# A change to a kernel

A Trainium2 kernel in raw Bass. Each change is traced through the code before it is run; then its result is given, and at the end why.

## The kernel

This version passes the check below. Parts that the changes do not touch are left out, as marked.

~~~python
from contextlib import ExitStack
import concourse.bass as bass
from concourse import mybir
ALU = mybir.AluOpType
ACT = mybir.ActivationFunctionType
F32 = mybir.dt.float32
I32 = mybir.dt.int32
U32 = mybir.dt.uint32
AX_X = mybir.AxisListType.X
P = 128
LN_EPS = 1e-5
RMS_EPS = 1e-6
TOP_K = 2
def selective_scan_moe_kernel(nc, x, A_log, D, x_proj_T, dt_proj_T, dt_bias, router_logits,
                              expert_weights, expert_scale, router_scale, out):
    T, DM = x.shape
    NS = A_log.shape[1]
    R = dt_proj_T.shape[0]
    E = router_logits.shape[1]
    H = DM
    KB = DM // P
    CH = 512
    NC = T // CH
    LAST = NC - 1
    TB = CH // P
    UNITS = KB * NS
    SCAN_STEPS = NC * UNITS
    REGION = T + P
    TAG = DM
    WCOL = DM + 1
    ROW = DM + 1 + E
    PER_CHUNK = TOP_K * CH // P
    FULL = [0, 0] + [PER_CHUNK * c + 1 for c in range(1, LAST)]
    TILES = (TOP_K * T - E) // P + E
    FIRST_TILE = {b: FULL[b] for b in range(1, LAST)}
    FIRST_TILE[LAST] = FULL[LAST]
    QUOTA = {b: FULL[b + 1] - FULL[b] for b in range(1, LAST)}
    QUOTA[LAST] = TILES - FULL[LAST]
    QMAX = max(QUOTA.values())
    assert PER_CHUNK == KB * TB // 2 == 8 and len(FULL) == NC
    HG, BR, BRR, DAR, HTR, RING = 3, 8, 4, 2, 2, 4
    XTR, AUXR = 2, 8
    ctx = ExitStack()
    with ctx:
        def sb(name, shape, dt=F32):
            return ctx.enter_context(nc.sbuf_tensor(name, shape, dt))
        def sem(name):
            return ctx.enter_context(nc.semaphore(name))
        sorted_rows = nc.dram_tensor("sorted_rows", [E * REGION + P, ROW], F32).ap()
        b_rows = nc.dram_tensor("b_rows", [NC * NS, CH], F32).ap()
        ident = sb("ident", [P, P])
        before = sb("before", [P, P])
        ones = sb("ones", [P, P])
        wx = sb("wx", [P, KB, R])
        wcb = sb("wcb", [P, KB, 2 * NS])
        wdt = sb("wdt", [P, DM])
        bdt = sb("bdt", [P, KB])
        a_neg = sb("a_neg", [P, KB, NS])
        d_skip = sb("d_skip", [P, KB])
        d_row = sb("d_row", [P, DM])
        rscale = sb("rscale", [P, KB])
        wr = sb("wr", [P, KB, E])
# ... lines 63 to 70 left out
        x2T = u[:].rearrange("p t (k j) -> p t k j", j=P)
        x_in = sb("x_in", [P, TB, DM])
        xn = sb("xn", [P, TB, DM])
        x1 = sb("x1", [P, 2, TB, DM])
        cb = sb("cb", [2 * NS, CH])
        ct = sb("ct", [P, 2, TB, NS])
# ... lines 77 to 113 left out
        taken = sb("taken", [1, E])
        zero_e = sb("zero_e", [1, E])
        base_e = sb("base_e", [1, E])
        jrow = sb("jrow", [1, QMAX])
        w3, v3 = (dr[0:1, i * CH // 2:i * CH // 2 + QMAX * E].rearrange("p (q e) -> p q e", e=E) for i in range(2))
        e_f = sb("e_f", [1, QMAX])
        jt = sb("jt", [1, QMAX])
        t_row = sb("t_row", [1, TILES], I32)
        t_exp = sb("t_exp", [1, TILES], I32)
        w_gu = sb("w_gu", [P, 2, KB, 2 * H])
        w_down = sb("w_down", [P, KB, DM])
        assert LAST % 2 == 1 and CH == DM
        TWO = 36
        down_w = [w_down, delta[:, 0]]
        d_diag = w_gu[:, 1, 0, 0:DM].rearrange("p (k j) -> p k j", j=P)
        xt = sb("xt", [P, XTR, DM])
        aux = sb("aux", [P, AUXR, 2])
        xT = sb("xT", [P, 2, KB, P])
        act = sb("act", [P, 2, H // P, P])
        ysb = sb("ysb", [P, 2, DM])
        bank = [ctx.enter_context(nc.psum_tensor(f"bank{i}", [P, 512], F32)) for i in range(8)]
        da, hT = bank[0:DAR], bank[DAR:DAR + HTR]
        ring = bank[DAR + HTR:] + da + hT
        assert KB == 4 and H // P == KB and len(bank) - DAR - HTR == RING and DAR + HTR == TB
        S = {n: sem(n) for n in (
            "weights_in consts a_exp a_ready wr_ready d_diag x_in_done b_stored var_ready var2_ready "
            "var_eps_ready var2_eps_ready rstd_ready rstd2_ready stats_ready stats2_ready mean_sq_ready "
            "rms_ready xn_ready base_half base_ready z_ready exp_z_ready softplus_ready delta_ready du_ready "
            "da_ready dbu_ready scan_done state_saved hT_full acc_done scaled sums_done x1_stored x2_ready "
            "ex_in ex_ready rows_ready slots_ready rows_out chosen_ready vec_own tables pad_ready "
            "pads_placed added tag_ready down_half").split()}
        ring_free = [sem(f"ring_free{i}") for i in range(len(ring))]
# ... lines 146 to 148 left out
        w_gu_in = [sem(f"w_gu_in{i}") for i in range(2)]
        xt_in = [sem(f"xt_in{i}") for i in range(XTR)]
        aux_in = [sem(f"aux_in{i}") for i in range(AUXR)]
        block = ctx.enter_context(nc.Block())
        def wait(eng, name, count):
            if count > 0:
                eng.wait_ge(S[name], count)
        EPI = dict(dv_st=3, sp_x1=33, gp_r=14, ac_n=12, gp_rms=15, gp_tag=16, pe_x2=14, ac_x2=15, pe_lgT=19,
                   ac_lgT=23, pe_lg=24, dv_route=25, ac_ex=26, pe_rank=26, dv_place=28, dv_table=30, gp_rows=35, per=1)
        EPI_FIRST = dict(dv_st=3, sp_x1=33, gp_r=13, ac_n=10, gp_rms=14, gp_tag=15, pe_x2=11, ac_x2=12, pe_lgT=14,
                         ac_lgT=16, pe_lg=17, dv_route=18, ac_ex=19, pe_rank=19, dv_place=21, dv_table=22, gp_rows=28, per=2)
        EPI_END = dict(dv_st=3, sp_x1=10, gp_r=7, ac_n=7, gp_rms=7, gp_tag=8, pe_x2=8, ac_x2=8, pe_lgT=9,
                       ac_lgT=9, pe_lg=10, dv_route=10, ac_ex=10, pe_rank=11, dv_place=11, dv_table=12, gp_rows=12, per=TB)
        SP_XIN, DV_ST, GP_R, AC_XN, PE_U, AC_U = 54, 12, 24, 22, 29, 30
        PE_RK, AC_RK, PE_CB, AC_CB, PE_CT, AC_CT, SP_B = 37, 41, 42, 46, 47, 48, 47
        PE_Z, AC_Z, GP_DELTA, GP_BASE = 44, 45, 54, 42
        SP_AHEAD = 12
        PE_LAG, DV_LAG = 5, 6
        EARLY, PART, HALF, AC_SCALE, PE_SUM, DV_SUM = 2, 6, 2, 5, 7, 3
        DV_PART = PART * TB + 6
        PE_BASED, PE_BASE, AC_BASE = 2, 56, 57
        AC_AHEAD = 2
        PASSES = [2] * 2 * KB + [1] + [2] * KB
        PIECES, SLOT = len(PASSES), sum(PASSES)
        UP, ROWS_T, DOWN = KB, 2 * KB, 2 * KB + 1
        FIRST_SLOT = 2 * UNITS + 36
        ROWS_OUT = {b: 31 if b == 1 else 39 if b < LAST else 36 for b in FIRST_TILE}
        GP_ADD = 8
        def epilogue(st):
            c, s = divmod(st, UNITS)
            if c > NC:
                c, s = NC, s + (c - NC) * UNITS
            if c == 0:
                return None, s, EPI
            return c - 1, s, EPI_FIRST if c == 2 else EPI if c < NC else EPI_END
        def room(s):
            at = EPI
            passes = 4.3 - 1
            passes += 1.9 * (s - at["dv_st"] in range(TB)) + 1.9 * (s - DV_ST in range(TB))
            passes += 5.4 * (s == at["dv_route"]) + 4.4 * (s == at["dv_place"]) + 13.4 * (s == at["dv_table"])
            passes -= 1 * (s - at["pe_x2"] in range(TB)) + 2 * (s - at["pe_lgT"] in range(KB)) + 1.5 * (s == at["pe_rank"])
            passes -= 1 * (s in range(PE_U, PE_U + 2 * KB, 2)) + 2 * (s - PE_RK in range(KB)) + 2 * (s - PE_CB in range(KB))
            passes -= 2 * (s in range(PE_Z, PE_Z + 3 * KB, 3)) + 1 * (s == PE_CT) + 1 * (s == at["pe_lg"])
            return max(0.8, passes)
        def parts(st, first, per):
            return range(max(0, (st - first) * per), min(TB, (st - first + 1) * per))
        def prologue(st):
            c, s = divmod(st, UNITS)
            return (c + 1 if c < LAST else None), s
        def summed(q):
            c, i = divmod(q, UNITS)
            return i % TB < HALF and i // TB < states(c)
        def states(c):
            return NS - 1 if c < EARLY else PART if c == EARLY else 0
        def scales(q):
            c, i = divmod(q, UNITS)
            n, t = divmod(i, TB)
            before = sum(states(d) for d in range(c)) + min(n, states(c)) if c < NC else EARLY * (NS - 1) + PART
            return HALF * before + (min(t, HALF) if c < NC and n < states(c) else 0)
        def adds(q):
            return q - scales(q)
        def sums(c, n, t):
            return HALF * (sum(states(d) - 1 for d in range(c)) + n) + t + 1
        per_chunk = sum(room(s) for s in range(UNITS))
        piece_step = {(-1, ROWS_T): FIRST_SLOT - 3}
        st, held, begun = FIRST_SLOT, 0.0, 0
        for g in range(TILES + 1):
            for r in range(PIECES):
                while True:
                    more = room(st % UNITS) * PER_CHUNK * SLOT / per_chunk if st < SCAN_STEPS else SLOT * PER_CHUNK / UNITS
                    if begun < held + more:
                        break
                    held += more
                    st += 1
                piece_step[g, r] = st
                begun += PASSES[r]
        STEPS = st + 40
        pieces_at = {}
        for (g, r), st in piece_step.items():
            pieces_at.setdefault(st, []).append((g, r))
        gelu_step = [piece_step[g, UP - 1] + 1 for g in range(TILES)]
        gate_step = [max(gelu_step[g] + 2, piece_step[g, ROWS_T - 1] + 1) for g in range(TILES)]
        xT_step = [piece_step[g - 1, ROWS_T] + 1 for g in range(TILES)]
        y_step = [piece_step[g + 1, PIECES - 1] + 1 for g in range(TILES)]
        assert all(gate_step[g] < piece_step[g + 1, DOWN] for g in range(TILES))
        gelu_at, gate_at, xT_at, y_at = ({st: g for g, st in enumerate(steps)}
                                         for steps in (gelu_step, gate_step, xT_step, y_step))
        add_at = {st + GP_ADD: g for g, st in enumerate(y_step)}
        def batch_of(g):
            return max(b for b in FIRST_TILE if FIRST_TILE[b] <= g)
        def down_buffer(g):
            if g < TWO:
                return 0, g
            return g % 2, (g - TWO) // 2 + (TWO if g % 2 == 0 else 0)
        first_step = {b: (b + 1) * UNITS + ROWS_OUT[b] for b in FIRST_TILE}
        gate_up_at = {piece_step[g - 2, ROWS_T - 1] + 1 if g >= 2 else FIRST_SLOT - 10 + 4 * g: g for g in range(TILES)}
        rows_at = {}
        for g in range(TILES):
            asked = piece_step[g - 3, ROWS_T] + 1 if g >= 3 else 0
            rows_at[max(asked, first_step[batch_of(g)], max(rows_at, default=0) + 1)] = g
        down_at = {}
        for g in range(TILES):
            for half in range(2):
                if g == 0:
                    asked = FIRST_SLOT
                elif g <= TWO:
                    asked = piece_step[g, DOWN + KB // 2 * (half + 1) - 1] + 1
                else:
                    asked = piece_step[g - 1, PIECES - 1] + 2
                down_at.setdefault(asked, []).append((g, half))
        assert len(gate_up_at) == len(rows_at) == TILES
        def rows_sent(c):
            return 16 + (c + 1) * (TB * TOP_K * 16)
        turn = {}
        taken_at, rounds = [-STEPS] * RING, [0] * len(ring)
        def take_turn(st, until, *what):
            b = min(range(RING), key=lambda i: taken_at[i])
            assert taken_at[b] <= st, (what, st, taken_at)
            turn[what] = (b, rounds[b])
            taken_at[b] = until
            rounds[b] += 1
        head = [("d",)] + [("u", 0, k) for k in range(KB)] + [("rk", 0), ("cb", 0), ("z", 0, 0), ("z", 0, 1),
                                                                     ("b", 0), ("z", 0, 2), ("z", 0, 3), ("ct", 0)]
        for i, what in enumerate(head):
            take_turn(i - 2 * UNITS, i - 2 * UNITS, *what)
        for st in range(STEPS):
            if PE_SUM <= st and summed(st - PE_SUM) and (st - PE_SUM) % UNITS < TB:
                c, t = divmod(st - PE_SUM, UNITS)
                take_turn(st, (c + 1) * UNITS + DV_SUM + t if c < EARLY else c * UNITS + DV_PART + t, "y", c, t)
            c, s, at = epilogue(st)
            if c is not None:
                for t in parts(s, at["pe_x2"], at["per"]):
                    if c < LAST:
                        take_turn(st, st - s + at["ac_x2"] + t // at["per"], "x2", c, t)
                if s == at["pe_lgT"] and c < LAST:
                    take_turn(st, st - s + at["ac_lgT"], "lgT", c)
                if s == at["pe_lg"] and c < LAST:
                    take_turn(st, st - s + at["dv_route"], "lg", c)
                if s == at["pe_rank"] and c < LAST:
                    take_turn(st, st - s + at["dv_place"], "rank", c)
            c, s = prologue(st)
# ... lines 290 to 301 left out
            for g, r in pieces_at.get(st, ()):
                if r == 0 and g < TILES:
                    take_turn(st, gelu_step[g], "gate", g)
                if r == UP and g < TILES:
                    take_turn(st, gate_step[g], "up", g)
                if r == ROWS_T and g + 1 < TILES:
                    take_turn(st, xT_step[g + 1], "xT", g + 1)
                if r == DOWN and g > 0:
# ... lines 310 to 312 left out
        def ring_bank(*what):
            return ring[turn[what][0]]
        def free(*what):
            return ring_free[turn[what][0]]
        def full(eng, *what):
            b, n = turn[what]
            eng.wait_ge(ring_full[b], n + 1)
        def taken_away(eng, *what):
            b, n = turn[what]
            eng.wait_ge(ring_free[b], n + 1)
        def bases(c):
            return TB * (c - PE_BASED if c > PE_BASED else 0)
        def base_made(eng, c, t):
            if 1 <= c <= PE_BASED:
                taken_away(eng, "base", c, t)
            else:
                eng.wait_ge(S["base_ready"], bases(c) + t + 1)
        class Chain:
            def __init__(self, eng, name):
                self.eng, self.name, self.k = eng, name, 0
            def did(self, ins):
                self.k += 1
                ins.then_inc(S[self.name], 1)
            def so_far(self):
                wait(self.eng, self.name, self.k)
            def link(self, ins):
                self.did(ins)
                self.so_far()
        IDENT, CONSTS = 2, 4
        WEIGHTS = 10
        @block.sync
        def _(sp):
            def load_x(c):
                if c >= 1:
                    for t in range(TB):
                        base_made(sp, c - 1, t)
                sp.dma_start(x_in[:], x[c * CH:(c + 1) * CH, :].rearrange("(b p) d -> p b d", p=P))\
                  .then_inc(S["x_in_done"], 16)
# ... lines 351 to 367 left out
            sp.wait_ge(S["consts"], CONSTS)
            sp.dma_start(out[T:T + P, :], pad_rows[:, 0:DM]).then_inc(S["x1_stored"], 16)
            def store_x1(c):
                sp.wait_ge(S["acc_done"], adds((c + 1) * UNITS))
                if c <= EARLY:
                    for t in range(HALF):
                        taken_away(sp, "y", c, t)
                sp.dma_start(out[c * CH:(c + 1) * CH, :].rearrange("(b p) d -> p b d", p=P), x1[:, c % 2])\
                  .then_inc(S["x1_stored"], 16)
            def store_b(c):
                taken_away(sp, "cb", c)
                sp.dma_start(b_rows[c * NS:(c + 1) * NS, :], cb[NS:2 * NS, :]).then_inc(S["b_stored"], 16)
            def spread_b(m):
                sp.wait_ge(S["b_stored"], (m // NS + 1) * 16)
                wait(sp, "dbu_ready", (m - BRR + 1) * KB)
                sp.dma_start(brep[:, m % BRR], b_rows[m:m + 1, :].partition_broadcast(P)).then_inc(brep_in[m % BRR], 16)
            def load_gate_up(g):
                wait(sp, "tables", batch_of(g))
                if g == 1:
                    full(sp, "base", PE_BASED, TB - 1)
                if g >= 2:
                    full(sp, "up", g - 2)
                e = sp.value_load(t_exp[0:1, g:g + 1], min_val=0, max_val=E - 1)
                sp.dma_start(w_gu[:, g % 2], expert_weights[bass.ds(e, 1), :, :, 0:2 * H].rearrange("a p k w -> (a p) k w"))\
                  .then_inc(w_gu_in[g % 2], 16)
            def load_down(g, half):
                b, n = down_buffer(g)
                if g == TWO + 1:
                    sp.wait_ge(S["da_ready"], LAST * UNITS)
                    sp.wait_ge(S["du_ready"], LAST * KB)
                elif g >= 1:
                    before = g - 1 if g <= TWO else g - 2
                    if half:
                        full(sp, "o", before)
                    else:
                        sp.wait_ge(S["down_half"], before + 1)
                e = sp.value_load(t_exp[0:1, g:g + 1], min_val=0, max_val=E - 1)
                ks = slice(half * KB // 2, (half + 1) * KB // 2)
                sp.dma_start(down_w[b][:, ks], expert_weights[bass.ds(e, 1), :, ks, 2 * H:2 * H + DM].rearrange("a p k w -> (a p) k w"))\
                  .then_inc(w_down_in[b][half], 16)
            def load_rows(g):
                b = batch_of(g)
                wait(sp, "tables", b)
                sp.wait_ge(S["rows_out"], rows_sent(b))
                if b == LAST:
                    sp.wait_ge(S["pads_placed"], 16 * E)
                if g >= XTR:
                    full(sp, "xT", g - XTR)
                else:
                    full(sp, "y", EARLY, g)
                wait(sp, "added", (g - AUXR + 1) * 16)
                row = sp.value_load(t_row[0:1, g:g + 1], min_val=0, max_val=E * REGION)
                e = sp.value_load(t_exp[0:1, g:g + 1], min_val=0, max_val=E - 1)
                sp.dma_start(xt[:, g % XTR], sorted_rows[bass.ds(row, P), 0:DM]).then_inc(xt_in[g % XTR], 16)
                sp.dma_start(aux[:, g % AUXR, 0:1], sorted_rows[bass.ds(row, P), TAG:TAG + 1],
                             allow_slow_non_contiguous=True).then_inc(aux_in[g % AUXR], 16)
                sp.dma_start(aux[:, g % AUXR, 1:2], sorted_rows[bass.ds(row, P), bass.ds(e + WCOL, 1)],
                             allow_slow_non_contiguous=True).then_inc(aux_in[g % AUXR], 16)
            store_b(0)
            load_x(1)
            for m in range(1, SP_AHEAD // KB):
                spread_b(m)
            for st in range(STEPS):
                c, s, at = epilogue(st)
                if c is not None and s == at["sp_x1"]:
                    store_x1(c)
                if (m := st + SP_AHEAD) % KB == 0 and m < SCAN_STEPS:
                    spread_b(m // KB)
                c, s = prologue(st)
                if c is not None:
                    if s == SP_XIN and c < LAST:
                        load_x(c + 1)
                    if s == SP_B:
                        store_b(c)
                if st in rows_at:
                    load_rows(rows_at[st])
                if st in gate_up_at:
                    load_gate_up(gate_up_at[st])
                for g, half in down_at.get(st, ()):
                    load_down(g, half)
            sp.wait_ge(S["x1_stored"], 16 * (NC + 1))
        @block.gpsimd
        def _(gp):
            def inverse_root(which, signal, mid, ready, shifted, count):
                gp.wait_ge(S[signal], count)
                gp.tensor_scalar(nmr[:, which], mv[:, which, :, 0], -1.0, None, ALU.mult).then_inc(S[mid], 1)
                gp.tensor_scalar(var_eps[:, which], mv[:, which, :, 1], LN_EPS, None, ALU.add).then_inc(S[mid], 1)
                gp.wait_ge(S[mid], 2 * count)
                gp.tensor_tensor(rstd[:, which], var_eps[:, which], neg_half[:], ALU.pow).then_inc(S[ready], 1)
                gp.wait_ge(S[ready], count)
                gp.tensor_tensor(nmr[:, which], nmr[:, which], rstd[:, which], ALU.mult).then_inc(S[shifted], 1)
            def inverse_rms(c):
                own = Chain(gp, "mean_sq_ready")
                own.k = 3 * c
                gp.wait_ge(S["rstd2_ready"], c + 1)
                own.link(gp.tensor_tensor(mean_sq[:], rstd[:, 1], rstd[:, 1], ALU.mult))
                own.link(gp.tensor_tensor(mean_sq[:], mean_sq[:], mv[:, 1, :, 1], ALU.mult))
                own.link(gp.tensor_scalar(mean_sq[:], mean_sq[:], RMS_EPS, None, ALU.add))
                gp.tensor_tensor(rrms[:], mean_sq[:], neg_half[:], ALU.pow).then_inc(S["rms_ready"], 1)
            def tag_rows(c):
                gp.wait_ge(S["rows_out"], rows_sent(c - 1))
                gp.iota(rows[:, :, TAG:TAG + 1].bitcast(I32), pattern=[[P, TB], [0, 1]], base=c * CH,
                        channel_multiplier=1).then_inc(S["tag_ready"], 1)
            def send_rows(c, k):
                if k == 0:
                    gp.wait_ge(S["slots_ready"], c + 1)
                    gp.wait_ge(S["rows_ready"], c + 1)
                    gp.wait_ge(S["tag_ready"], c + 1)
                gp.indirect_dma_start(out=sorted_rows,
                                      out_offset=bass.IndirectOffsetOnAxis(ap=slot[:, k // TOP_K, k % TOP_K:k % TOP_K + 1], axis=0),
                                      in_=rows[:, k // TOP_K, :], in_offset=None).then_inc(S["rows_out"], 16)
            def drive(st):
# ... lines 480 to 486 left out
                if n == 0:
                    gp.wait_ge(S["du_ready"], c * KB + (k + 1))
                wait(gp, "scan_done", st - BR + 1)
                gp.tensor_tensor(dbu[:, st % BR], du[:, c % 2, k], brep[:, m % BRR], ALU.mult).then_inc(S["dbu_ready"], 1)
            def time_step(c, k):
                gp.wait_ge(S["softplus_ready"], c * KB + (k + 1))
                gp.tensor_tensor(delta[:, c % 2, k], delta[:, c % 2, k], zabs[:, k % 2], ALU.add).then_inc(S["delta_ready"], 1)
            def times_u(c, k):
                gp.wait_ge(S["delta_ready"], c * KB + (k + 1))
                gp.tensor_tensor(du[:, c % 2, k], delta[:, c % 2, k], u[:, k], ALU.mult).then_inc(S["du_ready"], 1)
            def skip(c, t):
                if t == 0:
                    gp.wait_ge(S["xn_ready"], (c + 1) * TB)
                    taken_away(gp, "d")
                    if c >= 2:
                        gp.wait_ge(S["x1_stored"], c * 16)
                        gp.wait_ge(S["x2_ready"], (c - 1) * TB)
                gp.tensor_tensor(x1[:, c % 2, t], xn[:, t], d_row[:], ALU.mult).then_inc(S["base_half"], 1)
            def residual(c, t):
                gp.wait_ge(S["base_half"], bases(c) + t + 1)
                gp.tensor_tensor(x1[:, c % 2, t], x1[:, c % 2, t], x_in[:, t], ALU.add).then_inc(S["base_ready"], 1)
            def add_tile(g):
                b = batch_of(g)
                gp.wait_ge(S["x1_stored"], 16 * (b + 2))
                taken_away(gp, "o", g)
                wait(gp, "added", g * 16)
                gp.indirect_dma_start(out=out, out_offset=bass.IndirectOffsetOnAxis(ap=aux[:, g % AUXR, 0:1].bitcast(I32), axis=0),
                                      in_=ysb[:, g % 2], in_offset=None, compute_op=ALU.add).then_inc(S["added"], 16)
# ... lines 515 to 539 left out
            assert own.k == CONSTS
            gp.dma_start(sorted_rows[E * REGION:E * REGION + P, :], pad_rows[:]).then_inc(S["rows_out"], 16)
            for t in range(TB):
                skip(0, t)
                residual(0, t)
            for st in range(STEPS):
# ... lines 546 to 548 left out
                if c is not None:
# ... lines 550 to 555 left out
                    if s in range(at["gp_rows"], at["gp_rows"] + TB * TOP_K):
                        send_rows(c, s - at["gp_rows"])
                    if c == LAST and s == at["gp_rows"] + TB * TOP_K:
                        gp.wait_ge(S["pad_ready"], 1)
                        for e in range(E):
                            gp.indirect_dma_start(out=sorted_rows,
                                                  out_offset=bass.IndirectOffsetOnAxis(ap=pad_slot[:, e:e + 1], axis=0),
                                                  in_=pad_rows[:], in_offset=None).then_inc(S["pads_placed"], 16)
                c, s = prologue(st)
# ... lines 565 to 574 left out
                if st in add_at:
                    add_tile(add_at[st])
            gp.wait_ge(S["added"], 16 * TILES)
        @block.scalar
        def _(ac):
            nc.scalar.preload_act_table_set("natural_log_exp_and_others")
            def norm_x(c, t):
                if t == 0:
                    ac.wait_ge(S["stats_ready"], c + 1)
                    if c >= 1:
                        base_made(ac, c - 1, TB - 1)
                nc.scalar.activation(xn[:, t], x_in[:, t], ACT.Identity, bias=nmr[:, 0, t:t + 1],
                                     scale=rstd[:, 0, t:t + 1]).then_inc(S["xn_ready"], 1)
            def copy_u(c, k):
                full(ac, "u", c, k)
                if k == 0:
                    wait(ac, "du_ready", c * KB)
                if k == 0 and c >= 2:
                    full(ac, "lgT", c - 2)
                nc.scalar.copy(u[:, k], ring_bank("u", c, k)[:]).then_inc(free("u", c, k), 1)
            def copy_base(c, t):
                full(ac, "base", c, t)
                if t == 0 and c >= 2:
                    ac.wait_ge(S["x1_stored"], c * 16)
                nc.scalar.copy(x1[:, c % 2, t], ring_bank("base", c, t)[:]).then_inc(free("base", c, t), 1)
            def copy_rank(c):
                full(ac, "rk", c)
                wait(ac, "tables", c - 2)
                nc.scalar.copy(dr[:], ring_bank("rk", c)[:]).then_inc(free("rk", c), 1)
            def copy_cb(c):
                full(ac, "cb", c)
                wait(ac, "b_stored", c * 16)
                nc.scalar.copy(cb[:], ring_bank("cb", c)[0:2 * NS, :]).then_inc(free("cb", c), 1)
            def copy_ct(c):
                full(ac, "ct", c)
                wait(ac, "acc_done", adds(max(0, c - 1) * UNITS))
                nc.scalar.copy(ct[:, c % 2].rearrange("p b n -> p (b n)"), ring_bank("ct", c)[:, 0:TB * NS])\
                  .then_inc(free("ct", c), 1)
            def softplus_1(c, k):
                full(ac, "z", c, k)
                wait(ac, "delta_ready", c * KB + (k - 1))
                if k == 0:
                    wait(ac, "da_ready", (c - 1) * UNITS)
                    if c >= 2:
                        full(ac, "lg", c - 2)
                nc.scalar.activation(zabs[:, k % 2], ring_bank("z", c, k)[:], ACT.Abs, bias=bdt[:, k:k + 1])\
                  .then_inc(S["z_ready"], 1)
# ... lines 622 to 625 left out
            def softplus_2(c, k):
                ac.wait_ge(S["exp_z_ready"], c * KB + (k + 1))
                nc.scalar.activation(zabs[:, k % 2], zabs[:, k % 2], ACT.Ln, bias=1.0).then_inc(S["softplus_ready"], 1)
            def decay(st):
                c, i = divmod(st, UNITS)
                n, k = divmod(i, KB)
                if n == 0:
                    ac.wait_ge(S["delta_ready"], c * KB + (k + 1))
                wait(ac, "scan_done", st - DAR + 1)
                nc.scalar.activation(da[st % DAR][:], delta[:, c % 2, k], ACT.Exp, scale=a_neg[:, k, n:n + 1])\
                  .then_inc(S["da_ready"], 1)
            def scale(q):
                c, i = divmod(q, UNITS)
                n, t = divmod(i, TB)
                ac.wait_ge(S["hT_full"], q + 1)
                if n == 0:
                    taken_away(ac, "ct", c)
                    if c >= 1:
                        full(ac, "y", c - 1, t)
                else:
                    ac.wait_ge(S["sums_done"], sums(c, n - 1, t))
                nc.scalar.activation(xt[:, t], hT[q % HTR][:], ACT.Copy, scale=ct[:, c % 2, t, n:n + 1]).then_inc(S["scaled"], 1)
            def save_states(m):
                ac.wait_ge(S["scan_done"], (m + 1) * KB)
                nc.scalar.copy(state[:, m % NS, :], h[:, m % HG, :, CH - 1]).then_inc(S["state_saved"], 1)
            def norm_x1(c, t):
                if t == 0:
                    ac.wait_ge(S["stats2_ready"], c + 1)
                    ac.wait_ge(S["rows_out"], rows_sent(c - 1))
                nc.scalar.activation(rows[:, t, 0:DM], x1[:, c % 2, t], ACT.Identity, bias=nmr[:, 1, t:t + 1],
                                     scale=rstd[:, 1, t:t + 1]).then_inc(S["x2_ready"], 1)
            def copy_x2T(c, t):
                full(ac, "x2", c, t)
                if t == 0:
                    ac.wait_ge(S["du_ready"], min(c + 2, NC) * KB)
                nc.scalar.copy(x2T[:, t].rearrange("p k t -> p (k t)"), ring_bank("x2", c, t)[:]).then_inc(free("x2", c, t), 1)
            def copy_lgT(c):
                full(ac, "lgT", c)
                ac.wait_ge(S["delta_ready"], min(c + 2, NC) * KB)
                nc.scalar.copy(lgT, ring_bank("lgT", c)[0:E, :]).then_inc(free("lgT", c), 1)
            def exps(c):
                ac.wait_ge(S["ex_in"], c + 1)
                nc.scalar.activation(ex[:], ex[:], ACT.Exp).then_inc(S["ex_ready"], 1)
            def copy_xT(g):
                full(ac, "xT", g)
                if g >= 2:
                    full(ac, "up", g - 2)
                nc.scalar.copy(xT[:, g % 2].rearrange("p k t -> p (k t)"), ring_bank("xT", g)[:]).then_inc(free("xT", g), 1)
            def gelu(g):
                nc.scalar.preload_act_table_set("gelu_apprx_tanh_and_others")
# ... lines 676 to 681 left out
            def weigh(g):
                full(ac, "o", g)
                ac.wait_ge(aux_in[g % AUXR], (g // AUXR + 1) * 32)
                wait(ac, "added", (g - 1) * 16)
                nc.scalar.activation(ysb[:, g % 2], ring_bank("o", g)[:], ACT.Copy, scale=aux[:, g % AUXR, 1:2])\
                  .then_inc(free("o", g), 1)
# ... lines 688 to 755 left out
        def _(dv):
            V = nc.vector
            own = Chain(dv, "vec_own")
            def stats(which, src, t):
                own.did(V.bn_stats(st6[:, which, t], src))
            def aggregate(which, t, signal):
                own.so_far()
                last = V.bn_aggr(mv[:, which, t], st6[:, which, t])
                if t == TB - 1:
                    last.then_inc(S[signal], 1)
                else:
                    own.did(last)
            def scan(st):
# ... lines 769 to 773 left out
                if k == 0:
                    wait(dv, "state_saved", m - HG + 1)
                    wait(dv, "hT_full", (m - HG + 1) * TB)
                V.tensor_tensor_scan(h[:, m % HG, k], da[st % DAR][:], dbu[:, st % BR], state[:, n, k:k + 1], ALU.mult,
                                     ALU.add).then_inc(S["scan_done"], 1)
# ... lines 779 to 792 left out
            def add_sum(c, t, states):
                full(dv, "y", c, t)
                dv.wait_ge(S["acc_done"], adds(c * UNITS + (states - 1) * TB + t + 1))
                V.tensor_tensor(x1[:, c % 2, t], ring_bank("y", c, t)[:], x1[:, c % 2, t], ALU.add).then_inc(free("y", c, t), 1)
            def per_token(v):
                return v.unsqueeze(2).broadcast_to([P, TB, E])
# ... lines 799 to 817 left out
            def weights(c):
                dv.wait_ge(S["ex_ready"], c + 1)
                own.link(V.tensor_tensor(ex[:], ex[:], chosen[:, 1:], ALU.mult))
                own.link(V.tensor_reduce(s1[:], ex[:], axis=AX_X, op=ALU.add))
                own.link(V.reciprocal(s1[:], s1[:]))
                own.link(V.tensor_tensor(ex[:], ex[:], per_token(s1[:]), ALU.mult))
                dv.wait_ge(S["rows_out"], rows_sent(c - 1))
                V.tensor_tensor(rows[:, :, WCOL:WCOL + E], ex[:], escale[:].unsqueeze(1).broadcast_to([P, TB, E]),
                                ALU.mult).then_inc(S["rows_ready"], 1)
            def places(c):
                full(dv, "rank", c)
                counted = ring_bank("rank", c)
                own.did(V.tensor_tensor(place[:], counted[:, 0:TB * E].rearrange("p (b e) -> p b e", e=E),
                                        region_next[:].unsqueeze(1).broadcast_to([P, TB, E]), ALU.add))
                V.tensor_tensor(cnt[:], counted[:, TB * E:(TB + 1) * E], cnt[:], ALU.add).then_inc(free("rank", c), 1)
                own.so_far()
                own.link(V.tensor_tensor(oh[:], oh[:], place[:].unsqueeze(2).broadcast_to([P, TB, TOP_K, E]), ALU.mult))
                own.link(V.tensor_reduce(slotf[:], oh[:], axis=AX_X, op=ALU.add))
                V.tensor_copy(slot[:], slotf[:]).then_inc(S["slots_ready"], 1)
                taken_away(dv, "rank", c)
                own.did(V.tensor_tensor(region_next[:], cnt[:], region_of[:], ALU.add))
            def table(b):
                q, f = QUOTA[b], FIRST_TILE[b]
                J = jrow[:, 0:q].unsqueeze(2).broadcast_to([1, q, E])
                w, v, jq, eq = w3[:, 0:q], v3[:, 0:q], jt[:, 0:q], e_f[:, 0:q]
                def per_tile(a):
                    return a.unsqueeze(1).broadcast_to([1, q, E])
                if b == LAST:
                    own.so_far()
                    V.tensor_scalar(pad_slot[:], region_next[:], pid[:], None, ALU.add).then_inc(S["pad_ready"], 1)
                own.link(V.tensor_scalar(t_i[:], cnt[0:1, :], float(P - 1) if b == LAST else 0.0, None, ALU.add))
                own.link(V.tensor_scalar(t_i[:], t_i[:], P.bit_length() - 1, None, ALU.arith_shift_right))
                own.link(V.tensor_tensor(left[:], t_i[:], done[:], ALU.subtract))
                own.link(V.tensor_tensor_scan(incl[:], left[:], zero_e[:], 0.0, ALU.add, ALU.add))
                own.did(V.tensor_tensor(w, J, per_tile(incl[:]), ALU.is_ge))
                own.link(V.tensor_tensor(excl[:], incl[:], left[:], ALU.subtract))
                own.did(V.tensor_reduce(eq, w, axis=AX_X, op=ALU.add))
                own.link(V.tensor_tensor(base_e[:], done[:], excl[:], ALU.subtract))
                own.did(V.tensor_scalar(t_exp[:, f:f + q], eq, float(E - 1), None, ALU.min))
                own.did(V.tensor_tensor(w, iota_e[0:1, :].unsqueeze(1).broadcast_to([1, q, E]),
                                        eq.unsqueeze(2).broadcast_to([1, q, E]), ALU.is_equal))
                own.link(V.scalar_tensor_tensor(base_e[:], base_e[:], float(P), region_of[0:1, :], ALU.mult, ALU.add))
                own.link(V.scalar_tensor_tensor(v, J, float(P), per_tile(base_e[:]), ALU.mult, ALU.add))
                own.link(V.tensor_tensor(v, v, w, ALU.mult))
                own.did(V.tensor_reduce(jq, v, axis=AX_X, op=ALU.add))
                own.link(V.tensor_scalar(eq, eq, float(E), float(E * REGION), ALU.is_equal, ALU.mult))
                V.tensor_tensor(t_row[:, f:f + q], jq, eq, ALU.add).then_inc(S["tables"], 1)
                if b < LAST:
                    own.link(V.tensor_scalar(taken[:], excl[:], -1.0, float(q), ALU.mult, ALU.add))
                    own.link(V.tensor_tensor(taken[:], taken[:], left[:], ALU.min))
                    own.did(V.scalar_tensor_tensor(done[:], taken[:], 0.0, done[:], ALU.max, ALU.add))
            def gate(g):
                full(dv, "up", g)
                taken_away(dv, "gate", g)
                a = act[:, g % 2].rearrange("p k t -> p (k t)")
                V.tensor_tensor(a, a, ring_bank("up", g)[:], ALU.mult).then_inc(free("up", g), 1)
            def first_drive(k):
                dv.wait_ge(S["softplus_ready"], k + 1)
                V.tensor_tensor(delta[:, 0, k], delta[:, 0, k], zabs[:, k % 2], ALU.add).then_inc(S["delta_ready"], 1)
                dv.wait_ge(S["delta_ready"], k + 1)
                V.tensor_tensor(du[:, 0, k], delta[:, 0, k], u[:, k], ALU.mult).then_inc(S["du_ready"], 1)
# ... lines 879 to 885 left out
            for k in range(KB):
                V.tensor_scalar(d_diag[:, k], ident[:], d_skip[:, k:k + 1], None, ALU.mult).then_inc(S["d_diag"], 1)
            for k in range(KB):
                V.tensor_scalar(wr[:, k], wr[:, k], rscale[:, k:k + 1], float(DM) ** -0.5, ALU.mult,
                                ALU.mult).then_inc(S["wr_ready"], 1)
            dv.wait_ge(S["a_exp"], 1)
# ... lines 892 to 895 left out
            for st in range(STEPS):
# ... lines 897 to 900 left out
                if DV_LAG <= st < SCAN_STEPS + DV_LAG and not summed(st - DV_LAG):
                    accumulate(st - DV_LAG)
                if st - EARLY * UNITS - DV_PART in range(HALF):
                    add_sum(EARLY, st - EARLY * UNITS - DV_PART, PART + 1)
                if st in gate_at:
                    gate(gate_at[st])
                c, s, at = epilogue(st)
                if c is not None:
                    if s in range(at["dv_st"] + 1, at["dv_st"] + 1 + TB):
                        aggregate(1, s - at["dv_st"] - 1, "var2_ready")
                    if s in range(at["dv_st"], at["dv_st"] + TB):
                        t = s - at["dv_st"]
                        if c < EARLY and t < HALF:
                            add_sum(c, t, NS)
                            taken_away(dv, "y", c, t)
                        dv.wait_ge(S["acc_done"], adds((c + 1) * UNITS - TB + t + 1))
                        stats(1, x1[:, c % 2, t], t)
                    if s == at["dv_route"]:
                        route(c)
                    if s == at["dv_place"]:
                        weights(c)
                        places(c)
                    if s == at["dv_table"] and c >= 1:
                        table(c)
                c, s = prologue(st)
                if c is not None:
                    if s in range(DV_ST + 1, DV_ST + 1 + TB):
                        aggregate(0, s - DV_ST - 1, "var_ready")
                    if s in range(DV_ST, DV_ST + TB):
                        if s == DV_ST:
                            dv.wait_ge(S["x_in_done"], (c + 1) * 16)
                            dv.wait_ge(S["stats_ready"], c)
                        stats(0, x_in[:, s - DV_ST], s - DV_ST)
        @block.tensor
        def _(pe):
            def begin(*what):
                b, n = turn[what]
                if n > 0:
                    pe.wait_ge(ring_free[b], n)
                elif b >= RING:
                    pe.wait_ge(S["scan_done"], SCAN_STEPS)
                    pe.wait_ge(S["acc_done"], adds(SCAN_STEPS))
                return ring[b]
            def ended(ins, *what):
                ins.then_inc(ring_full[turn[what][0]], 1)
            def transpose_xn(c, k):
                if k == 0:
                    pe.wait_ge(S["xn_ready"], (c + 1) * TB)
                to = begin("u", c, k)
                for t in range(TB):
                    last = nc.tensor.transpose(to[:, t * P:(t + 1) * P], xn[:, t, k * P:(k + 1) * P], ident[:])
                ended(last, "u", c, k)
            def base(c, t):
                to = begin("base", c, t)
                nc.tensor.matmul(to[:], ident[:], x_in[:, t], start=True, stop=False)
                for k in range(KB):
                    last = nc.tensor.matmul(to[:, k * P:(k + 1) * P], u[:, k, t * P:(t + 1) * P], d_diag[:, k], start=False,
                                            stop=k == KB - 1)
                ended(last, "base", c, t)
            def project_rank(c, k):
                if k == 0:
                    begin("rk", c)
                taken_away(pe, "u", c, k)
                last = nc.tensor.matmul(ring_bank("rk", c)[:], wx[:, k, :], u[:, k, :], start=k == 0, stop=k == KB - 1)
                if k == KB - 1:
                    ended(last, "rk", c)
            def project_cb(c, k):
                if k == 0:
                    begin("cb", c)
                last = nc.tensor.matmul(ring_bank("cb", c)[0:2 * NS, :], wcb[:, k, :], u[:, k, :], start=k == 0, stop=k == KB - 1)
                if k == KB - 1:
                    ended(last, "cb", c)
            def spread_first():
                taken_away(pe, "cb", 0)
                to = begin("b", 0)
                ended(nc.tensor.matmul(to[:], ident[0:2 * NS, NS:NS + 1].broadcast_to([2 * NS, P]), cb[:], start=True, stop=True),
                      "b", 0)
            def transpose_c(c):
                taken_away(pe, "cb", c)
                to = begin("ct", c)
                for t in range(TB):
                    last = nc.tensor.transpose(to[:, t * NS:(t + 1) * NS], cb[0:NS, t * P:(t + 1) * P], ident[0:NS, 0:NS])
                ended(last, "ct", c)
            def time_rank(c, k):
                if k == 0:
                    taken_away(pe, "rk", c)
                to = begin("z", c, k)
                ended(nc.tensor.matmul(to[:], wdt[:, k * P:(k + 1) * P], dr[:], start=True, stop=True), "z", c, k)
            def transpose_h(q):
# ... lines 990 to 992 left out
                if q >= HTR and summed(q - HTR):
                    pe.wait_ge(S["scaled"], scales(q - HTR + 1))
                elif q >= HTR:
                    pe.wait_ge(S["acc_done"], adds(q - HTR + 1))
                for k in range(KB):
                    last = nc.tensor.transpose(hT[q % HTR][:, k * P:(k + 1) * P], h[:, m % HG, k, t * P:(t + 1) * P], ident[:])
                last.then_inc(S["hT_full"], 1)
            def add_up(q):
                c, i = divmod(q, UNITS)
                n, t = divmod(i, TB)
                if n == 0:
                    begin("y", c, t)
                pe.wait_ge(S["scaled"], scales(q + 1))
                last = nc.tensor.matmul(ring_bank("y", c, t)[:], ident[:], xt[:, t], start=n == 0, stop=n == states(c) - 1)
                if n == states(c) - 1:
                    ended(last, "y", c, t)
                else:
                    last.then_inc(S["sums_done"], 1)
            def transpose_x2(c, t):
                pe.wait_ge(S["x2_ready"], c * TB + (t + 1))
                to = begin("x2", c, t)
                for k in range(KB):
                    last = nc.tensor.transpose(to[:, k * P:(k + 1) * P], rows[:, t, k * P:(k + 1) * P], ident[:])
                ended(last, "x2", c, t)
            def logits(c, k):
                if k == 0:
                    begin("lgT", c)
                    for t in range(TB):
                        taken_away(pe, "x2", c, t)
                last = nc.tensor.matmul(ring_bank("lgT", c)[0:E, :], wr[:, k, :], x2T[:, :, k, :], start=k == 0, stop=k == KB - 1)
                if k == KB - 1:
                    ended(last, "lgT", c)
            def transpose_logits(c):
                taken_away(pe, "lgT", c)
                to = begin("lg", c)
                for t in range(TB):
                    last = nc.tensor.transpose(to[:, t * E:(t + 1) * E], lgT[:, t * P:(t + 1) * P], ident[0:E, 0:E])
                ended(last, "lg", c)
            def rank(c):
                pe.wait_ge(S["chosen_ready"], c + 1)
                to = begin("rank", c)
                nc.tensor.matmul(to[:, 0:TB * E], before[:], chosen[:, 1:].rearrange("p b e -> p (b e)"), start=True, stop=False)
                nc.tensor.matmul(to[:, 0:TB * E], ones[:], upto[:, 0:TB].rearrange("p b e -> p (b e)"), start=False, stop=True)
                ended(nc.tensor.matmul(to[:, TB * E:(TB + 1) * E], ones[:], upto[:, TB], start=True, stop=True), "rank", c)
            def transpose_rows(g):
                pe.wait_ge(xt_in[g % XTR], (g // XTR + 1) * 16)
                to = begin("xT", g)
                for k in range(KB):
                    last = nc.tensor.transpose(to[:, k * P:(k + 1) * P], xt[:, g % XTR, k * P:(k + 1) * P], ident[:])
                ended(last, "xT", g)
            def gate_up(g, half, j):
                what = "up" if half else "gate"
                if j == 0:
                    begin(what, g)
                if j == 0 and half == 0:
                    pe.wait_ge(w_gu_in[g % 2], (g // 2 + 1) * 16)
                    taken_away(pe, "xT", g)
                for k in range(KB):
                    last = nc.tensor.matmul(ring_bank(what, g)[:, j * P:(j + 1) * P],
                                            w_gu[:, g % 2, k, half * H + j * P:half * H + (j + 1) * P], xT[:, g % 2, k, :],
                                            start=k == 0, stop=k == KB - 1)
                if j == H // P - 1:
                    ended(last, what, g)
            def down(g, k):
# ... lines 1057 to 1060 left out
                if k % (KB // 2) == 0:
                    pe.wait_ge(w_down_in[b][k // (KB // 2)], (n + 1) * 16)
                last = nc.tensor.matmul(ring_bank("o", g)[:], act[:, g % 2, k, :], down_w[b][:, k, :], start=k == 0, stop=k == KB - 1)
                if k == KB // 2 - 1:
                    last.then_inc(S["down_half"], 1)
# ... lines 1066 to 1068 left out
            pe.wait_ge(S["d_diag"], KB)
            to = begin("d")
            for k in range(KB):
                last = nc.tensor.matmul(to[:, k * P:(k + 1) * P], ones[:], d_diag[:, k], start=True, stop=True)
            ended(last, "d")
            for k in range(KB):
# ... lines 1075 to 1123 left out
def kernel(L0_attn_x, L0_attn_A_log, L0_attn_D, L0_attn_x_proj_w, L0_attn_dt_proj_w, L0_attn_dt_proj_b,
# ... lines 1125 to 1128 left out
    def columns(v):
        return np.asarray(v).reshape(-1, P).T
    x = np.asarray(L0_attn_x)
    B, T, DM = x.shape
    gating = np.asarray(L0_ffn_gating_einsum)
    down = np.asarray(L0_ffn_linear)
    E, _, H, F = gating.shape
# ... lines 1136 to 1151 left out
    args = [nc.dram_tensor(n, a.shape, mybir.dt.from_np(a.dtype), kind="ExternalInput").ap() for n, a in arrays.items()]
    out = nc.dram_tensor("out", (B * T + P, DM), F32, kind="ExternalOutput").ap()
# ... lines 1154 to 1157 left out
~~~

## The check

Each version is built for the chip and then run in the instruction-level simulator with its race detector on. The run must end, and the outputs must be finite and agree with the reference within bounds. A version can fail by a data race, a semaphore race, a deadlock, NaN or inf, wrong values, a read of memory that it has not written, or a refusal by the build. The simulator fills memory that was never written with NaN and refuses most reads of bytes that still belong to an earlier tile.

## Change 1, to the kernel above

~~~diff
--- before.py
+++ after.py
@@ -30,11 +30,10 @@
     WCOL = DM + 1
     ROW = DM + 1 + E
     PER_CHUNK = TOP_K * CH // P
-    FULL = [0, 0] + [PER_CHUNK * c + 1 for c in range(1, LAST)]
+    FULL = [0] + [PER_CHUNK * c + 1 for c in range(LAST)]
     TILES = (TOP_K * T - E) // P + E
-    FIRST_TILE = {b: FULL[b] for b in range(1, LAST)}
-    FIRST_TILE[LAST] = FULL[LAST]
-    QUOTA = {b: FULL[b + 1] - FULL[b] for b in range(1, LAST)}
+    FIRST_TILE = {b: FULL[b] for b in range(NC)}
+    QUOTA = {b: FULL[b + 1] - FULL[b] for b in range(LAST)}
     QUOTA[LAST] = TILES - FULL[LAST]
     QMAX = max(QUOTA.values())
     assert PER_CHUNK == KB * TB // 2 == 8 and len(FULL) == NC
@@ -126,6 +125,7 @@
         TWO = 36
         down_w = [w_down, delta[:, 0]]
         d_diag = w_gu[:, 1, 0, 0:DM].rearrange("p (k j) -> p k j", j=P)
+        first_xt = w_gu[:, 1, 1, 0:DM]
         xt = sb("xt", [P, XTR, DM])
         aux = sb("aux", [P, AUXR, 2])
         xT = sb("xT", [P, 2, KB, P])
@@ -172,7 +172,7 @@
         PIECES, SLOT = len(PASSES), sum(PASSES)
         UP, ROWS_T, DOWN = KB, 2 * KB, 2 * KB + 1
         FIRST_SLOT = 2 * UNITS + 36
-        ROWS_OUT = {b: 31 if b == 1 else 39 if b < LAST else 36 for b in FIRST_TILE}
+        ROWS_OUT = {b: 48 if b == 0 else 31 for b in FIRST_TILE}
         GP_ADD = 8
         def epilogue(st):
             c, s = divmod(st, UNITS)
@@ -180,9 +180,9 @@
                 c, s = NC, s + (c - NC) * UNITS
             if c == 0:
                 return None, s, EPI
-            return c - 1, s, EPI_FIRST if c == 2 else EPI if c < NC else EPI_END
+            return c - 1, s, EPI if c == 1 else EPI_FIRST if c < NC else EPI_END
         def room(s):
-            at = EPI
+            at = EPI_FIRST
             passes = 4.3 - 1
             passes += 1.9 * (s - at["dv_st"] in range(TB)) + 1.9 * (s - DV_ST in range(TB))
             passes += 5.4 * (s == at["dv_route"]) + 4.4 * (s == at["dv_place"]) + 13.4 * (s == at["dv_table"])
@@ -210,9 +210,11 @@
         def sums(c, n, t):
             return HALF * (sum(states(d) - 1 for d in range(c)) + n) + t + 1
         per_chunk = sum(room(s) for s in range(UNITS))
-        piece_step = {(-1, ROWS_T): FIRST_SLOT - 3}
+        piece_step = {(-1, ROWS_T): 2 * UNITS - 2}
+        for r in range(PIECES):
+            piece_step[0, r] = 2 * UNITS + r if r < ROWS_T else FIRST_SLOT - 3
         st, held, begun = FIRST_SLOT, 0.0, 0
-        for g in range(TILES + 1):
+        for g in range(1, TILES + 1):
             for r in range(PIECES):
                 while True:
                     more = room(st % UNITS) * PER_CHUNK * SLOT / per_chunk if st < SCAN_STEPS else SLOT * PER_CHUNK / UNITS
@@ -241,7 +243,8 @@
                 return 0, g
             return g % 2, (g - TWO) // 2 + (TWO if g % 2 == 0 else 0)
         first_step = {b: (b + 1) * UNITS + ROWS_OUT[b] for b in FIRST_TILE}
-        gate_up_at = {piece_step[g - 2, ROWS_T - 1] + 1 if g >= 2 else FIRST_SLOT - 10 + 4 * g: g for g in range(TILES)}
+        gate_up_at = {piece_step[g - 2, ROWS_T - 1] + 1 if g >= 3 else FIRST_SLOT - 10 + 4 * g if g >= 1 else UNITS + 36:
+                      g for g in range(TILES)}
         rows_at = {}
         for g in range(TILES):
             asked = piece_step[g - 3, ROWS_T] + 1 if g >= 3 else 0
@@ -257,6 +260,8 @@
                     asked = piece_step[g - 1, PIECES - 1] + 2
                 down_at.setdefault(asked, []).append((g, half))
         assert len(gate_up_at) == len(rows_at) == TILES
+        def rows_of(g):
+            return xt[:, g % XTR] if g else first_xt
         def rows_sent(c):
             return 16 + (c + 1) * (TB * TOP_K * 16)
         turn = {}
@@ -382,9 +387,10 @@
                 wait(sp, "dbu_ready", (m - BRR + 1) * KB)
                 sp.dma_start(brep[:, m % BRR], b_rows[m:m + 1, :].partition_broadcast(P)).then_inc(brep_in[m % BRR], 16)
             def load_gate_up(g):
-                wait(sp, "tables", batch_of(g))
+                wait(sp, "tables", batch_of(g) + 1)
                 if g == 1:
                     full(sp, "base", PE_BASED, TB - 1)
+                    full(sp, "xT", 0)
                 if g >= 2:
                     full(sp, "up", g - 2)
                 e = sp.value_load(t_exp[0:1, g:g + 1], min_val=0, max_val=E - 1)
@@ -407,18 +413,18 @@
                   .then_inc(w_down_in[b][half], 16)
             def load_rows(g):
                 b = batch_of(g)
-                wait(sp, "tables", b)
+                wait(sp, "tables", b + 1)
                 sp.wait_ge(S["rows_out"], rows_sent(b))
                 if b == LAST:
                     sp.wait_ge(S["pads_placed"], 16 * E)
-                if g >= XTR:
+                if g > XTR:
                     full(sp, "xT", g - XTR)
-                else:
-                    full(sp, "y", EARLY, g)
+                elif g >= 1:
+                    full(sp, "y", EARLY, g % XTR)
                 wait(sp, "added", (g - AUXR + 1) * 16)
                 row = sp.value_load(t_row[0:1, g:g + 1], min_val=0, max_val=E * REGION)
                 e = sp.value_load(t_exp[0:1, g:g + 1], min_val=0, max_val=E - 1)
-                sp.dma_start(xt[:, g % XTR], sorted_rows[bass.ds(row, P), 0:DM]).then_inc(xt_in[g % XTR], 16)
+                sp.dma_start(rows_of(g), sorted_rows[bass.ds(row, P), 0:DM]).then_inc(xt_in[g % XTR], 16)
                 sp.dma_start(aux[:, g % AUXR, 0:1], sorted_rows[bass.ds(row, P), TAG:TAG + 1],
                              allow_slow_non_contiguous=True).then_inc(aux_in[g % AUXR], 16)
                 sp.dma_start(aux[:, g % AUXR, 1:2], sorted_rows[bass.ds(row, P), bass.ds(e + WCOL, 1)],
@@ -599,7 +605,7 @@
                 nc.scalar.copy(x1[:, c % 2, t], ring_bank("base", c, t)[:]).then_inc(free("base", c, t), 1)
             def copy_rank(c):
                 full(ac, "rk", c)
-                wait(ac, "tables", c - 2)
+                wait(ac, "tables", c - 1)
                 nc.scalar.copy(dr[:], ring_bank("rk", c)[:]).then_inc(free("rk", c), 1)
             def copy_cb(c):
                 full(ac, "cb", c)
@@ -920,7 +926,7 @@
                     if s == at["dv_place"]:
                         weights(c)
                         places(c)
-                    if s == at["dv_table"] and c >= 1:
+                    if s == at["dv_table"]:
                         table(c)
                 c, s = prologue(st)
                 if c is not None:
@@ -1038,7 +1044,7 @@
                 pe.wait_ge(xt_in[g % XTR], (g // XTR + 1) * 16)
                 to = begin("xT", g)
                 for k in range(KB):
-                    last = nc.tensor.transpose(to[:, k * P:(k + 1) * P], xt[:, g % XTR, k * P:(k + 1) * P], ident[:])
+                    last = nc.tensor.transpose(to[:, k * P:(k + 1) * P], rows_of(g)[:, k * P:(k + 1) * P], ident[:])
                 ended(last, "xT", g)
             def gate_up(g, half, j):
                 what = "up" if half else "gate"
~~~

### Trace

1. Hunks in order.
 - `FULL`, `FIRST_TILE`, `QUOTA`: batch 0 is added.
 - `first_xt = w_gu[:, 1, 1, 0:DM]`: new home for tile 0's rows.
 - `ROWS_OUT`: 48 for b=0, else 31.
 - `epilogue` and `room`: `EPI_FIRST` for later chunks.
 - `piece_step`: tile 0 goes to 2*UNITS+r; the main loop starts at g=1.
 - `gate_up_at`: tile 0 at UNITS+36; `rows_of` is added.
 - `load_gate_up`, `load_rows`: `tables` counts go up by 1, `full xT 0` is added, the `y` condition changes.
 - `copy_rank`: waits `c - 1`.
 - DVE: `table(c)` also for c=0. PE: `transpose_rows` reads `rows_of(g)`.

2. Sizes. KB=4, TB=4 and CH=DM=512 follow from the asserts. NS, T and E are not printed; UNITS=64 (NS=16), T=4096 and E=8 fit TWO=36 and LAST odd, and are assumed here. Then NC=4, TILES=31+8=39, FULL=[0,1,9,17], QUOTA={0:1,1:8,2:8,3:22}, and QMAX stays 22. w3 needs 176 of the 256 columns it has.

3. Is one full tile certain after chunk 0? There are 1024 entries over 8 experts; at most 8*127=1016 can sit in partial tiles, so at least one is full. After chunk 1 at least 9 are full, after chunk 2 at least 17. The quotas match. The counting in `table(0)` with q=1 takes done += max(min(q-excl,left),0), which also suits one tile.

4. `tables` counts. `table(0)` makes it 1, so batch b needs b+1; both SP waits say so. `copy_rank(c)` overwrites dr, which w3/v3 share. It runs in step chunk c-1 at s=41, after `table(c-2)` at s=30 or 22, whose count is c-1: matches. copy_rank(2) waits 1, copy_rank(3) waits 2, copy_rank(1) waits nothing and no table precedes it.

5. May `table(0)` write dr while PE reads it in `time_rank(1,k)`? DVE reaches step 94 after scans of chunk 1. They consume decays, and `decay` waits `delta_ready` for chunk 1, itself behind `z`. The scan's own waits are partly left out, but it reads the decay bank. Order is carried from z to DVE.

6. `first_xt` bytes. `d_diag` is w_gu[:,1,0,0:512]; first_xt is row k=1, so disjoint. Within the printed lines, the other writer of slot 1 is load_gate_up(1), which now has `full(sp, "xT", 0)`. That increment is on the last transpose, and transpose_rows(0) waited `xt_in[0]` 16, so both the read and the earlier DMA write are complete. Shape [P,512], sliced by 128, is a legal PE operand.

7. xt slots. load_rows(1): `y` EARLY, 1, slot 1. load_rows(2): g > XTR is false, so `y` EARLY, 0, slot 0. Those are the last `add_up` reads of xt[:,t]. load_rows(3): full xT 1, slot 1. load_rows(38): full xT 36. Is xt_in[0] mixed between tiles 0 and 2? load_rows(2) follows load_gate_up(1) on SP (158 before 160), which waited xT 0, so the count of 16 had been met and consumed.

8. SP schedule. load_gate_up(0) at 100 needs table(0) at DVE step 94. load_rows(0) at 112 needs sends at gp steps 99..106; SP has already issued spreads 12 steps ahead, so no cycle. load_rows(1) at 159 waits tables 2 (step 150), sends 156..163, y EARLY (PE step 156). PE's transpose_rows(1) at 161 waits for that; GP at 163 needs scans only to about 156. It progresses.

9. Middle trip, chunk 2 now on `EPI_FIRST`: rows sent at 220..227, load_rows(9) at 223. room sums to about 208.6, scale 0.959; transpose_rows(9) is piece (8,8), begun=191, placed about 224. PE stalls on GP 227, and GP's drive there needs scan near 220, whose h slots need hT only to unit about 212, already transposed. Spreads reach step 235. A stall, not a cycle. load_gate_up(9) at about 216 needs table(2) at 214: fine.

10. Ring turns, `assert taken_at[b] <= st`. Step 126: y(1,0), y(1,1) are held to 131/132, base(2,·) is done by 124, xT 0 takes a bank to 127. Gate 0 runs 128→132, up 0 132→136, y(2,·) at 135, 136: at most three held at once. At 139 and 140 two x2 beside two y: four, exactly full.

11. Does chunk 2's paired x2 at s=11,12 overflow beside tiles? Cumulative passes are about 108.6 after s=10 and 110.8 after s=11. Tile 5 starts at 100: gate s8→11, up s10→13, o(3) freed at s8. At s=11: up plus two x2 is three. At s=12 the same. xT(6) and o(4) start at s=13, when x2 is free. rank at s=19 until 21 meets gate and up of tile 6: three. At s=21: xT, o, with up and rank expiring. s=22: o, gate, up. No assertion fires in the printed turns.

12. Early tile bank use at s=36..50: gate 36→40, up 40→45, cb, z: three at s=44; at s=47 o, z, ct. Some take_turn calls and their release steps are left out, so those figures use the AC steps. `gate_step[0]` = max(134,136)=136, below piece (1,DOWN), so that assert holds too.

13. `add_tile(0)`, b=0, waits x1_stored 32: pad store plus store 0. Can store 1 supply some of the 32? store_x1(1) is issued after load_x(3), which waits base(2) copied, and copy_base(2) waited x1_stored 32. So 32 is exact. Tile 0 holds tokens of chunk 0 only, already stored. Adds beside a later chunk's store touch other rows; batch 1 adds likewise run beside store_x1(2).

14. sorted_rows: load_rows(0) waits rows_sent(0)=144. Are increments of chunk 1 mixed in? `weights(1)` and `norm_x1(1)` wait 144 first, so they come after. Later sends fill other rows, past the full tile.

15. w_gu slot 0: load_gate_up(0) now starts at 100 instead of 154; printed lines show no other use of it. load_gate_up(2) at 162 waits up 0 (PE 135). gelu 0 at 132 writes act[:,0]; the table-set handling is left out. load_down(0) stays at 164 while down 0 runs about 174.

16. Forecast: no fault was found. The riskiest access is load_rows(0) into `first_xt`, closed by `full(sp, "xT", 0)` in load_gate_up(1). The residual risks are unseen aliases of early-used buffers and the unprinted ring turns; the expected result is a pass.

Verdict before the run: it passes the check (chance of passing: 82 in 100).

### Result

The version passed the check.

## Why change 1 passed

A near version deadlocked:

~~~text
DeadlockException: Deadlock detected!
simulate(): machine quiescent with 7 timeline(s) still parked — deadlock:
  Core 0: PE waits for SP, SP waits for PE.
  Core 0: PE is stuck at I-18529 (EventSemaphore, just before kernel.py:1047): xt_in1 (Sem176) is 64 and must be >= 80. SP I-1130 (DMACopy, kernel.py:427) would add 16, but comes 21 instructions after I-1069, where SP is stuck; 30 more instructions would add to it.
  Core 0: SP is stuck at I-1069 (TensorLoad, kernel.py:410): down_half (Sem148) is 7 and must be >= 8. PE I-18549 (Matmult, kernel.py:1069) would add 1, but comes 16 instructions after I-18529, where PE is stuck; 63 more instructions would add to it.
[cut]
~~~

From that version to this one:

~~~diff
--- before.py
+++ after.py
@@ -173,5 +173,5 @@
         UP, ROWS_T, DOWN = KB, 2 * KB, 2 * KB + 1
         FIRST_SLOT = 2 * UNITS + 36
-        ROWS_OUT = {b: 48 if b == 0 else 31 if b == 1 else 39 if b < LAST else 31 for b in FIRST_TILE}
+        ROWS_OUT = {b: 48 if b == 0 else 31 for b in FIRST_TILE}
         GP_ADD = 8
         def epilogue(st):
@@ -181,7 +181,7 @@
             if c == 0:
                 return None, s, EPI
-            return c - 1, s, EPI_FIRST if c == 2 else EPI if c < NC else EPI_END
+            return c - 1, s, EPI if c == 1 else EPI_FIRST if c < NC else EPI_END
         def room(s):
-            at = EPI
+            at = EPI_FIRST
             passes = 4.3 - 1
             passes += 1.9 * (s - at["dv_st"] in range(TB)) + 1.9 * (s - DV_ST in range(TB))
~~~

A tight place is tile 9, the first of batch 2. PE runs `transpose_rows(9)` as piece (8, `ROWS_T`), ahead of `down(7)`. On SP, `load_down(8, 0)` waits `S["down_half"]` >= 8, which `down(7)` raises. So `load_rows(9)` must be issued on SP before `load_down(8, 0)`.

Here `ROWS_OUT` is 31, so `load_rows(9)` comes at 192 + 31 = 223. With the `EPI_FIRST` room total of about 208.6, piece (8, `ROWS_T`) falls at about 224 and `load_down(8, 0)` at about 226. The order holds. `EPI_FIRST` for chunk 2 also puts its row sends at 220..227, which `load_rows(9)` waits for through `rows_sent`.

The near version used 39 for batch 2, so `load_rows(9)` came at 231, and its sends at 227..234. The message fits exactly: `xt_in1` is 64 and must be 80, which is (9 // 2 + 1) * 16; `down_half` is 7 and must be 8. SP's stuck TensorLoad stands 21 instructions before the DMA that PE needs. The deciding rule comes from code and message: each queue stops at its first unmet wait, so the load must stand ahead of the SP wait that depends on its use. Whether 31 alone would suffice with the old `epilogue` was not run.

On a chip. No chip run of this version is shown, and a pass in the simulator leaves that open.

The trace in hindsight. The forecast was right. Step 9 decided it: it puts `load_rows(9)` at 223 before `transpose_rows(9)` at about 224, and sends at 220..227. It never names `load_down(8, 0)` at about 226, the other half of the near version's cycle, so the SP order was only implied.

A false step. Step 11: "meets gate and up of tile 6: three". Gate 6 is held only until s=19 (piece (6, 3) falls at s=18), so at s=19 rank and up make two.

Steps 5, 12 and 15 leaned on left-out lines, and step 2 assumed sizes. The pass settles the doubts about unseen aliases and unprinted turns as far as the simulator tests them.

To carry over. When a load's step is retimed on a queue that also holds waits for a later consumer, place it against those waits for the first tile of every batch: it must be issued before any wait that its own use releases.
